# A change to a kernel

A Trainium2 kernel in raw Bass. Each change is traced through the code before it is run; then its result is given, and at the end why.

## The inputs

From the reference program:

~~~python
kernel_name = 'mk_xattn_ffn_d1_seqx_r2_7a18c0'
~~~

The reference program's inputs, by name, type and shape:

~~~text
x: float32 [16, 512, 512]
ctx_1024: float32 [16, 77, 512]
mask_Bx1xSxS2_ik0: int32 [16, 1, 512, 77]
L0_xattn_w_q: float32 [512, 512]
L0_xattn_b_q: float32 [512]
L0_xattn_w_k: float32 [512, 512]
L0_xattn_b_k: float32 [512]
L0_xattn_w_v: float32 [512, 512]
L0_xattn_b_v: float32 [512]
L0_xattn_w_out: float32 [512, 512]
L0_xattn_b_out: float32 [512]
L0_ffn_ln_gamma: float32 [512]
L0_ffn_ln_beta: float32 [512]
L0_ffn_fc1_q: int32 [512, 2048]
L0_ffn_fc1_scales: float32 [4, 2048]
L0_ffn_fc1_bias: float32 [2048]
L0_ffn_fc2_q: int32 [2048, 512]
L0_ffn_fc2_scales: float32 [16, 512]
L0_ffn_fc2_bias: float32 [512]
~~~

## The kernel

This version passes the check below. Parts that the changes do not touch are left out, as marked.

~~~python
from contextlib import ExitStack
import concourse.bass as bass
from concourse import mybir
F32 = mybir.dt.float32
F32R = mybir.dt.float32r
I32 = mybir.dt.int32
# ... lines 7 to 12 stand in the diff
BATCH, SEQ, DM = 16, 512, 512
KEYS = 77
HEADS, DK = 16, 32
FF = 2048
EPS = 1e-5
ZERO_POINT = 128.0
# ... lines 19 to 21 left out
KT = DM // P
HG = P // DK
GK = HG * KEYS
NF = FF // P
CUTS = (0, 103, 206, GK)
CTX = BATCH * KEYS
CHUNK_B = 4
CHUNK = CHUNK_B * KEYS
LAST = BATCH - 1
# ... lines 31 to 39 left out
def wait(eng, sem, value):
    if isinstance(value, int) and value <= 0:
        return
    eng.wait_ge(sem, value)
def by_parity(b, par):
    return b - par if par else b
def one(ap, b):
    return ap[b:b + 1] if isinstance(b, int) else ap[bass.ds(b, 1)]
def keys_and_values(nc, outer, ctxT, wT, b_k, b_v, k_dram, v_dram, w_q, w_o, k_diag, v_diag):
    ROWS = [(r, min(P, CTX - r)) for r in range(0, CTX, P)]
    NR = len(ROWS)
    NC = BATCH // CHUNK_B
    with ExitStack() as ctx:
        def sb(name, shape, dt=F32):
            return ctx.enter_context(nc.sbuf_tensor(name, shape, dt))
        def sem(name):
            return ctx.enter_context(nc.semaphore(name))
# ... lines 57 to 66 left out
        bank = [ctx.enter_context(nc.psum_tensor(f"kv_bank{i}", [P, 512], F32)) for i in range(4)]
        split_to = [w_k, w_v, w_q, w_o]
        factor = [1.0, 1.0, SCALE, 1.0]
        w_in = [sem(f"w_in{i}") for i in range(4)]
        c_in = [sem(f"ctx_in{i}") for i in range(NC)]
        bias_in = sem("kv_bias_in")
        w_hi, w_lo = sem("kv_w_hi"), sem("kv_w_lo")
        c_hi, c_lo = sem("ctx_hi"), sem("ctx_lo")
        full = sem("kv_full")
        k_hi, k_lo = sem("k_hi"), sem("k_lo")
        v_sum, v_hi, v_lo = sem("v_sum"), sem("v_hi"), sem("v_lo")
        k_kept = [sem(f"k_kept{i}") for i in range(2)]
        v_kept = [sem(f"v_kept{i}") for i in range(2)]
        block = ctx.enter_context(nc.Block())
        NK = NC * KT
        @block.sync
        def _(sp):
# ... lines 84 to 95 left out
            for c in range(2, NC):
                sp.wait_ge(c_lo, c - 1)
# ... lines 98 to 101 left out
            for n in range(NK):
                c, g = n // KT, n % KT
                sp.wait_ge(k_lo, n + 1)
                for part in (HI, LO):
                    sp.dma_start(
                        k_dram[c * CHUNK_B:(c + 1) * CHUNK_B, :, part, g, :].rearrange("b p k -> p b k").bitcast(F32),
                        k_out[n % 2][:, part, :].rearrange("p (b k) -> p b k", k=KEYS).bitcast(F32),
# ... lines 109 to 122 left out
        def _(act):
            def hi_w(i):
                act.wait_ge(w_in[i], 16)
                nc.scalar.activation(split_to[i][:, HI, :, :], raw[i % 2][:, :, :], ACT.Copy,
                                     scale=factor[i]).then_inc(w_hi, 1)
            def hi_ctx(c):
                act.wait_ge(c_in[c], 16)
                nc.scalar.activation(ctx_s[:, HI, :, c * CHUNK:(c + 1) * CHUNK], ctx_raw[c % 2][:, :, :],
                                     ACT.Copy).then_inc(c_hi, 1)
# ... lines 132 to 147 left out
            for r, (row, rows) in enumerate(ROWS):
# ... lines 149 to 151 left out
                nc.scalar.activation(v_out[r % 2][0:rows, HI, :], v32[r % 2][0:rows, :], ACT.Copy).then_inc(v_hi, 1)
        @block.vector
        def _(dve):
            def lo_w(i):
                dve.wait_ge(w_hi, i + 1)
                nc.vector.scalar_tensor_tensor(
                    out=split_to[i][:, LO, :, :], in0=raw[i % 2][:, :, :], scalar=factor[i],
                    in1=split_to[i][:, HI, :, :].bitcast(F32), op0=ALU.mult, op1=ALU.subtract).then_inc(w_lo, 1)
            def lo_ctx(c):
                dve.wait_ge(c_hi, c + 1)
                cols = slice(c * CHUNK, (c + 1) * CHUNK)
                nc.vector.tensor_tensor(ctx_s[:, LO, :, cols], ctx_raw[c % 2][:, :, :],
                                        ctx_s[:, HI, :, cols].bitcast(F32), ALU.subtract).then_inc(c_lo, 1)
# ... lines 165 to 170 left out
            for n in range(NK):
                g = n % KT
                dve.wait_ge(k_hi, n + 1)
                nc.vector.scalar_tensor_tensor(
                    out=k_out[n % 2][:, LO, :], in0=bank[n % 4][:, 0:CHUNK], scalar=bk[:, g:g + 1],
                    in1=k_out[n % 2][:, HI, :].bitcast(F32), op0=ALU.add, op1=ALU.subtract).then_inc(k_lo, 1)
                if n in (4, 8):
                    lo_w(1 + n // 4)
            def lo_v(r):
                rows = ROWS[r][1]
                dve.wait_ge(v_hi, r + 1)
                nc.vector.tensor_tensor(v_out[r % 2][0:rows, LO, :], v32[r % 2][0:rows, :],
                                        v_out[r % 2][0:rows, HI, :].bitcast(F32), ALU.subtract).then_inc(v_lo, 1)
            for r, (row, rows) in enumerate(ROWS):
                dve.wait_ge(full, NK + r + 1)
                wait(dve, v_lo, r - 1)
                nc.vector.tensor_tensor(v32[r % 2][0:rows, :], bank[(NK + r) % 4][0:rows, :], bv[0:rows, :],
                                        ALU.add).then_inc(v_sum, 1)
# ... lines 189 to 192 left out
        def _(pe):
            for n in range(NK):
# ... lines 195 to 197 left out
                if g == 0:
                    pe.wait_ge(c_lo, c + 1)
                if n >= 4:
                    pe.wait_ge(k_lo, n - 3)
                for i, (s, m) in enumerate(PASSES):
                    for k in range(KT):
                        mm = nc.tensor.matmul(bank[n % 4][:, 0:CHUNK], w_k[:, s, k, g * P:(g + 1) * P],
                                              ctx_s[:, m, k, c * CHUNK:(c + 1) * CHUNK],
                                              start=(i == 0 and k == 0), stop=(i == 2 and k == KT - 1))
                mm.then_inc(full, 1)
            pe.wait_ge(w_lo, 2)
            for r, (row, rows) in enumerate(ROWS):
# ... lines 210 to 213 left out
                for i, (s, m) in enumerate(PASSES):
                    for k in range(KT):
                        mm = nc.tensor.matmul(bank[(NK + r) % 4][0:rows, :], ctx_s[:, s, k, row:row + rows],
                                              w_v[:, m, k, :],
                                              start=(i == 0 and k == 0), stop=(i == 2 and k == KT - 1))
                mm.then_inc(full, 1)
# ... lines 220 to 241 left out
def attention(nc, x, mask, b_q, b_o, ident_dram, k_dram, v_dram, x2_dram, w_q, w_o, k_diag, v_diag):
    with ExitStack() as ctx:
        def sb(name, shape, dt=F32):
            return ctx.enter_context(nc.sbuf_tensor(name, shape, dt))
        def sem(name):
            return ctx.enter_context(nc.semaphore(name))
# ... lines 248 to 271 left out
        score = ctx.enter_context(nc.psum_tensor("score", [P, TT, 512], F32))
        work = [ctx.enter_context(nc.psum_tensor(f"work{i}", [P, 512], F32)) for i in range(2)]
        tbank = [ctx.enter_context(nc.psum_tensor(f"tbank{i}", [P, 512], F32)) for i in range(2)]
        const_in = sem("const_in")
        x_in = sem("x_in")
        mask_in, k_in, v_in = ([sem(f"{n}{i}") for i in range(2)] for n in ("mask_in", "k_in", "v_in"))
        res_in = [sem(f"res_in{t}") for t in range(TT)]
        x2_out = [sem(f"x2_out{t}") for t in range(TT)]
        half_set, ln_own, var_done, rstd_done, ln_done, xn_done = (
            sem(n) for n in ("half_set", "ln_own", "var_done", "rstd_done", "ln_done", "xn_done"))
        bias_done, res_ready = sem("bias_done"), sem("res_ready")
        work_full, work_free = sem("work_full"), sem("work_free")
        t_full, t_hi, t_lo = sem("t_full"), sem("t_hi"), sem("t_lo")
        x_hi, q_hi, a_hi = sem("x_hi"), sem("q_hi"), sem("a_hi")
        score_full, masked, peaked, bq_done = (sem(n) for n in ("score_full", "masked", "peaked", "bq_done"))
        exp_done, totalled, inverted, normed = (sem(n) for n in ("exp_done", "totalled", "inverted", "normed"))
        block = ctx.enter_context(nc.Block())
        def run(eng, start, body, end):
            start()
            body(0, 0)
            body(1, 1)
            with eng.Fori(1, BATCH // 2 - 1) as pair:
                body(pair * 2, 0)
                body(pair * 2 + 1, 1)
            body(BATCH - 2, 0)
            body(LAST, 1)
            end()
        def exists(b):
            return not isinstance(b, int) or 0 <= b < BATCH
        @block.sync
        def _(sp):
# ... lines 303 to 342 left out
            def start():
                load_x(0)
                sp.dma_start(ident[:, :], ident_dram).then_inc(const_in, 16)
                sp.dma_start(bq_in[:, :], b_q).then_inc(const_in, 16)
                sp.dma_start(bo[:, :], b_o.partition_broadcast(P)).then_inc(const_in, 16)
                load_mask(0, 0)
                load_k(0, 0)
                load_x(1)
                load_k(1, 1)
                load_mask(1, 1)
                load_v(0, 0)
            def body(b, par):
                load_res(b - 1, 0)
                load_x(b + 2)
                load_res(b - 1, 1)
                load_res(b - 1, 2)
                load_k(b + 2, par)
                store_x2(b - 2, 3)
                load_v(b + 1, 1 - par)
                load_res(b - 1, 3)
                load_mask(b + 2, par)
                for t in range(3):
                    store_x2(b - 1, t)
            def end():
                store_x2(LAST - 1, 3)
                for t in range(TT):
                    load_res(LAST, t)
                for t in range(TT):
                    store_x2(LAST, t)
                for t in range(TT):
                    sp.wait_ge(x2_out[t], 16 * BATCH)
            run(sp, start, body, end)
        @block.gpsimd
        def _(pool):
# ... lines 377 to 383 left out
            def add_bo(b, t):
                if exists(b):
                    pool.wait_ge(res_in[t], b * 16 + 16)
                    nc.gpsimd.tensor_tensor(res[:, t, :], res[:, t, :], bo[:, :], ALU.add).then_inc(res_ready, 1)
# ... lines 388 to 393 left out
            def start():
                nc.gpsimd.memset(minus_half[:, :], -0.5).then_inc(half_set, 1)
                pool.wait_ge(half_set, 1)
                finish_ln(0)
                finish_ln(1)
                norm(0, 0)
                pool.wait_ge(const_in, 48)
            def body(b, par):
                norm(b, 1)
                add_bo(b - 1, 0)
                norm(b, 2)
                add_bo(b - 1, 1)
                norm(b, 3)
                finish_ln(b + 2)
                add_bo(b - 1, 2)
                norm(b + 1, 0)
                add_bo(b - 1, 3)
            def end():
                for t in range(TT):
                    add_bo(LAST, t)
            run(pool, start, body, end)
        @block.scalar
        def _(act):
# ... lines 417 to 422 left out
            def x_his(b, k):
                if exists(b):
# ... lines 425 to 427 left out
                    nc.scalar.activation(xT[:, HI, k, :], tbank[bank_of(f"A{k}", b)][:, :],
                                         ACT.Copy).then_inc(x_hi, 1)
# ... lines 430 to 435 left out
            def t_his(b, g, t):
# ... lines 437 to 443 left out
                nc.scalar.activation(pT[0:n, g % 2, HI, t, :], tbank[bank_of(f"T{g}{t}", b)][0:n, :],
                                     ACT.Copy).then_inc(t_hi, 1)
            def exps(b, g, t):
                if exists(b):
                    if t == 0:
                        act.wait_ge(peaked, b * KT + (g + 1))
# ... lines 450 to 455 left out
            def a_his(b, par, g):
                if exists(b):
# ... lines 458 to 460 left out
                    nc.scalar.activation(aT[:, par, HI, g, :], work[bank_of(f"V{g}", b)][:, :],
                                         ACT.Copy).then_inc(a_hi, 1)
            def start():
                make_xn(0, range(TT))
                for k in range(KT):
                    x_his(0, k)
                act.wait_ge(bq_done, 1)
                for g in range(KT):
                    q_his(0, g)
                make_xn(1, range(TT))
                for t in range(TT):
                    exps(0, 0, t)
                for k in range(KT):
                    x_his(1, k)
                for t in range(TT):
                    exps(0, 1, t)
            def body(b, par):
                for g in range(KT):
                    eb, eg = (b, g + 2) if g < 2 else (b + 1, g - 2)
                    t_his(b, g, 0)
                    t_his(b, g, 1)
                    exps(eb, eg, 0)
                    exps(eb, eg, 1)
                    t_his(b, g, 2)
                    exps(eb, eg, 2)
                    q_his(b + 1, g)
                    if g == 2:
                        make_xn(b + 2, (0, 1))
                    exps(eb, eg, 3)
                    if g == 2:
                        make_xn(b + 2, (2, 3))
                    if g == 3:
                        for k in range(KT):
                            x_his(b + 2, k)
                    if g == 0:
                        a_his(b - 1, 1 - par, 3)
                    else:
                        a_his(b, par, g - 1)
            def end():
                a_his(LAST, 1, 3)
            run(act, start, body, end)
        @block.vector
        def _(dve):
# ... lines 504 to 510 left out
            def layernorm(b):
                if exists(b):
# ... lines 513 to 517 left out
                    nc.vector.tensor_scalar(var_eps[:, :], mv[:, :, 1], EPS, None, ALU.add).then_inc(var_done, 1)
# ... lines 519 to 524 left out
            def x_los(b, k):
                if exists(b):
                    dve.wait_ge(x_hi, b * KT + (k + 1))
                    nc.vector.tensor_tensor(xT[:, LO, k, :], tbank[bank_of(f"A{k}", b)][:, :],
                                            xT[:, HI, k, :].bitcast(F32), ALU.subtract).then_inc(t_lo, 1)
            def q_los(b, g):
                if exists(b):
                    dve.wait_ge(q_hi, b * KT + (g + 1))
                    nc.vector.scalar_tensor_tensor(
                        out=qT[:, g % 2, LO, :], in0=work[bank_of(f"Q{g}", b)][:, :], scalar=bq[:, g:g + 1],
                        in1=qT[:, g % 2, HI, :].bitcast(F32), op0=ALU.add, op1=ALU.subtract).then_inc(work_free, 1)
            def t_los(b, g, t):
                n = CUTS[t + 1] - CUTS[t]
                dve.wait_ge(t_hi, (b * KT + g) * 3 + (t + 1))
                nc.vector.tensor_tensor(pT[0:n, g % 2, LO, t, :], tbank[bank_of(f"T{g}{t}", b)][0:n, :],
                                        pT[0:n, g % 2, HI, t, :].bitcast(F32), ALU.subtract).then_inc(t_lo, 1)
            def a_los(b, par, g):
                if exists(b):
                    dve.wait_ge(a_hi, b * KT + (g + 1))
                    nc.vector.tensor_tensor(aT[:, par, LO, g, :], work[bank_of(f"V{g}", b)][:, :],
                                            aT[:, par, HI, g, :].bitcast(F32), ALU.subtract).then_inc(work_free, 1)
            def mask_scores(b, par, g):
                if exists(b):
# ... lines 548 to 552 left out
                    nc.vector.tensor_tensor(
# ... lines 554 to 556 left out
                        ALU.add).then_inc(masked, 1)
            def by_head(g):
                return prob[:, g, :, :].rearrange("p t (h k) -> p (t h) k", k=KEYS)
            def peaks(b, g):
                if exists(b):
                    dve.wait_ge(masked, b * KT + (g + 1))
                    nc.vector.tensor_reduce(neg_peak[:, g, :], by_head(g), AX.X, ALU.max,
                                            negate=True).then_inc(peaked, 1)
            def totals(b, g):
                if exists(b):
                    dve.wait_ge(exp_done, b * KT + (g + 1))
                    nc.vector.tensor_reduce(total[:, g, :], by_head(g), AX.X, ALU.add).then_inc(totalled, 1)
                    dve.wait_ge(totalled, b * KT + (g + 1))
                    nc.vector.reciprocal(inv[:, g, :], total[:, g, :]).then_inc(inverted, 1)
            def project(b, t):
                if exists(b):
                    dve.wait_ge(work_full, ordinal(f"O{t}", b) + 1)
                    dve.wait_ge(res_ready, b * TT + (t + 1))
                    nc.vector.tensor_tensor(res[:, t, :], work[bank_of(f"O{t}", b)][:, :], res[:, t, :],
                                            ALU.add).then_inc(work_free, 1)
            def start():
                nc.vector.memset(carrier[:, 0:1], 0.0)
                token_stats(0, range(TT))
                layernorm(0)
                dve.wait_ge(const_in, 48)
                nc.vector.tensor_scalar(bq[:, :], bq_in[:, :], SCALE, None, ALU.mult).then_inc(bq_done, 1)
                make_bias(0, 0)
                for k in range(KT):
                    x_los(0, k)
                dve.wait_ge(bq_done, 1)
                q_los(0, 0)
                q_los(0, 1)
                mask_scores(0, 0, 0)
                q_los(0, 2)
                peaks(0, 0)
                mask_scores(0, 0, 1)
                q_los(0, 3)
                token_stats(1, range(TT))
                layernorm(1)
                peaks(0, 1)
                mask_scores(0, 0, 2)
                peaks(0, 2)
                for k in range(KT):
                    x_los(1, k)
                totals(0, 0)
                totals(0, 1)
            def body(b, par):
                for g in range(KT):
                    t_los(b, g, 0)
                    t_los(b, g, 1)
                    if g == 0:
                        mask_scores(b, par, 3)
                    else:
                        mask_scores(b + 1, 1 - par, g - 1)
                    t_los(b, g, 2)
                    if g == 0:
                        peaks(b, 3)
                    else:
                        peaks(b + 1, g - 1)
                    q_los(b + 1, g)
                    if g == 3:
                        x_los(b + 2, 0)
                        x_los(b + 2, 1)
                    if g == 0:
                        project(b - 2, 3)
                        make_bias(b + 1, 1 - par)
                        token_stats(b + 2, (0, 1))
                        totals(b, 2)
                        a_los(b - 1, 1 - par, 3)
                    else:
                        project(b - 1, g - 1)
                        if g == 1:
                            token_stats(b + 2, (2, 3))
                            totals(b, 3)
                            layernorm(b + 2)
                        else:
                            totals(b + 1, g - 2)
                        if g == 3:
                            x_los(b + 2, 2)
                            x_los(b + 2, 3)
                        a_los(b, par, g - 1)
            def end():
                project(LAST - 1, 3)
                a_los(LAST, 1, 3)
                for t in range(TT):
                    project(LAST, t)
            run(dve, start, body, end)
        @block.tensor
        def _(pe):
# ... lines 646 to 651 left out
            def transpose_x(b, k):
                if exists(b):
# ... lines 654 to 656 left out
                    for t in range(TT):
                        mm = nc.tensor.transpose(to[:, t * P:(t + 1) * P], x_sb[:, t, k * P:(k + 1) * P],
                                                 ident[:, :])
                    mm.then_inc(t_full, 1)
            def queries(b, g):
                if exists(b):
# ... lines 663 to 665 left out
                    for i, (s, m) in enumerate(PASSES):
                        for k in range(KT):
                            mm = nc.tensor.matmul(to[:, :], w_q[:, s, k, g * P:(g + 1) * P], xT[:, m, k, :],
                                                  start=(i == 0 and k == 0), stop=(i == 2 and k == KT - 1))
                    mm.then_inc(work_full, 1)
            def scores(b, par, g):
                if exists(b):
# ... lines 673 to 676 left out
                    for t in range(TT):
                        for i, (s, m) in enumerate(PASSES):
                            mm = nc.tensor.matmul(score[:, t, 0:GK], qT[:, g % 2, s, t * P:(t + 1) * P],
                                                  k_diag[:, par, m * KT + g, :], start=(i == 0), stop=(i == 2))
                    mm.then_inc(score_full, 1)
            def transpose_p(b, g, t):
# ... lines 683 to 685 left out
                for tt in range(TT):
                    mm = nc.tensor.transpose(to[0:CUTS[t + 1] - CUTS[t], tt * P:(tt + 1) * P],
                                             prob[:, g, tt, CUTS[t]:CUTS[t + 1]], ident[:, :])
                mm.then_inc(t_full, 1)
            def weigh_values(b, par, g):
                if exists(b):
# ... lines 692 to 695 left out
                    for t in range(3):
                        n = CUTS[t + 1] - CUTS[t]
                        for i, (s, m) in enumerate(PASSES):
                            mm = nc.tensor.matmul(to[:, :], v_diag[0:n, par, t, s * KT + g, :],
                                                  pT[0:n, g % 2, m, t, :],
                                                  start=(t == 0 and i == 0), stop=(t == 2 and i == 2))
                    mm.then_inc(work_full, 1)
            def project(b, par, t):
                if exists(b):
# ... lines 705 to 707 left out
                    for i, (s, m) in enumerate(PASSES):
                        for g in range(KT):
                            mm = nc.tensor.matmul(to[:, :], aT[:, par, s, g, t * P:(t + 1) * P], w_o[:, m, g, :],
                                                  start=(i == 0 and g == 0), stop=(i == 2 and g == KT - 1))
                    mm.then_inc(work_full, 1)
            def start():
                pe.wait_ge(const_in, 48)
                for k in range(KT):
                    transpose_x(0, k)
                queries(0, 0)
                queries(0, 1)
                scores(0, 0, 0)
                queries(0, 2)
                scores(0, 0, 1)
                queries(0, 3)
                scores(0, 0, 2)
                for k in range(KT):
                    transpose_x(1, k)
            def body(b, par):
                for g in range(KT):
                    transpose_p(b, g, 0)
                    transpose_p(b, g, 1)
                    if g == 0:
                        scores(b, par, 3)
                    else:
                        scores(b + 1, 1 - par, g - 1)
                    transpose_p(b, g, 2)
                    queries(b + 1, g)
                    if g == 0:
                        project(b - 2, par, 3)
                        weigh_values(b - 1, 1 - par, 3)
                    else:
                        if g == 3:
                            transpose_x(b + 2, 0)
                            transpose_x(b + 2, 1)
                        project(b - 1, 1 - par, g - 1)
                        if g == 3:
                            transpose_x(b + 2, 2)
                            transpose_x(b + 2, 3)
                        weigh_values(b, par, g - 1)
            def end():
                project(LAST - 1, 0, 3)
                weigh_values(LAST, 1, 3)
                for t in range(TT):
                    project(LAST, 1, t)
            run(pe, start, body, end)
def feed_forward(nc, x2_dram, out, ident_dram, gamma, beta, q1, s1, b1, q2, s2, b2):
    with ExitStack() as ctx:
        def sb(name, shape, dt=F32):
            return ctx.enter_context(nc.sbuf_tensor(name, shape, dt))
        def sem(name):
# ... lines 759 to 770 stand in the diff
        b1_col = sb("b1_col", [P, NF])
        b2_half = sb("b2_half", [P, DM])
        x2 = sb("x2", [P, 2, TT, DM])
        h = sb("h", [P, TT, DM])
        h_f = sb("h_f", [P, 2, SEQ])
        stats, mv = sb("stats3", [P, TT, 6]), sb("mv3", [P, TT, 2])
# ... lines 777 to 779 left out
        h_scale, h_shift = rstds[:, 1, :], sb("h_shift", [P, TT])
        u_scale, u_shift = sb("u_scale", [P, TT]), sb("u_shift", [P, TT])
        y = sb("y", [P, 2, SEQ])
        th = sb("th", [P, 2, SEQ])
        a = sb("a", [P, 2, 2, SEQ], F32R)
        acc = ctx.enter_context(nc.psum_tensor("acc", [P, TT, 512], F32))
# ... lines 786 to 792 stand in the diff
            sem(n) for n in ("half_set3", "ln_own3", "var_done3", "rstd_done3", "ln_done3"))
        h_done, r_done, res_done = sem("h_done"), sem("r_done"), sem("res_done")
        h_full, h_scaled, h_hi, h_lo = sem("h_full"), sem("h_scaled"), sem("h_hi"), sem("h_lo")
        g_full, y_begun, added, th_done, a_done, a_hi, a_lo = (
            sem(n) for n in ("g_full", "y_begun", "added", "th_done", "a_done", "a_hi3", "a_lo3"))
        f2_done, acc_full, out_ready = sem("f2_done"), sem("acc_full"), sem("out_ready")
        block = ctx.enter_context(nc.Block())
        AHEAD = 2
# ... lines 801 to 803 left out
        NEXT_H = {10: 0, 11: 1, 12: 2, 13: 3}
        NEXT_RES = {12: (0, 1), 13: (2, 3)}
        H_EARLY = (0, 1)
        def run(eng, start, body, end):
            start()
            body(0, 0)
            body(1, 1)
            with eng.Fori(1, BATCH // 2 - 1) as pair:
                body(pair * 2, 0)
                body(pair * 2 + 1, 1)
            body(BATCH - 2, 0)
            body(LAST, 1)
            end()
        def exists(b):
            return not isinstance(b, int) or 0 <= b < BATCH
        def first(b):
            return isinstance(b, int) and b == 0
        def back(b, f, steps):
            return (b, f - steps) if f >= steps else (b - 1, f - steps + NF)
        @block.sync
        def _(sp):
# ... lines 825 to 836 left out
            def load_w(f):
                if f >= LOADS:
                    sp.wait_ge(w2_lo, f - LOADS + 1)
                cols = slice(f * P, (f + 1) * P)
                sp.dma_start(w1_codes[:, :, cols], q1.rearrange("(k p) n -> p k n", p=P)[:, :, cols]
                             ).then_inc(w_in[f % LOADS], 16)
                sp.dma_start(w2_codes[:, LO, f, :], q2[cols, :]).then_inc(w_in[f % LOADS], 16)
                sp.dma_start(w2_f[:, HI, f, :], s2[f, :].partition_broadcast(P)).then_inc(w_in[f % LOADS], 16)
            def start():
                load_x2(0, 0)
                load_w(0)
                for to, of in ((ident, ident_dram), (gam, gamma), (bet, beta), (b1_col, b1)):
                    sp.dma_start(to[:, :], of).then_inc(const_in, 16)
                sp.dma_start(s1_col[:, :, :], s1).then_inc(const_in, 16)
                load_w(1)
                sp.dma_start(b2_half[:, :], b2.partition_broadcast(P)).then_inc(const_in, 16)
                load_w(2)
                load_x2(1, 1)
                for f in range(3, NF):
                    load_w(f)
            def body(b, par):
                if not first(b):
                    store(b - 1, 1 - par)
                    load_x2(b + 1, 1 - par)
            def end():
                store(LAST, 1)
                for i in range(2):
                    sp.wait_ge(out_kept[i], 8 * TT * BATCH)
            run(sp, start, body, end)
        @block.gpsimd
        def _(pool):
            def residual(b, par):
                if exists(b):
                    for t in range(TT):
                        pool.wait_ge(r_done, b * TT + (t + 1))
                        nc.gpsimd.tensor_tensor(x2[:, par, t, :], x2[:, par, t, :], b2_half[:, :],
                                                ALU.add).then_inc(res_done, 1)
            def finish_ln(b):
                if exists(b):
# ... lines 876 to 878 left out
                                            ALU.pow).then_inc(rstd_done, 1)
                    pool.wait_ge(rstd_done, b + 1)
                    nc.gpsimd.tensor_tensor(h_shift[:, :], neg_mean[:, :], h_scale, ALU.mult).then_inc(ln_done, 1)
                    nc.gpsimd.tensor_tensor(u_shift[:, :], neg_mean[:, :], rstds[:, 0, :], ALU.mult).then_inc(ln_done, 1)
                    nc.gpsimd.tensor_scalar(u_scale[:, :], rstds[:, 0, :], 1.0, None, ALU.add).then_inc(ln_done, 1)
# ... lines 884 to 895 stand in the diff
                        pool.wait_ge(h_hi, b * KT + (k + 1))
                        nc.gpsimd.tensor_tensor(hT[par][:, LO, k, :], h_f[:, k % 2, :],
                                                hT[par][:, HI, k, :].bitcast(F32), ALU.subtract).then_inc(h_lo, 1)
            def start():
                nc.gpsimd.memset(minus_half[:, :, :], -0.5).then_inc(half_set, 1)
# ... lines 901 to 922 stand in the diff
            def make_h(b, par, tiles):
                if exists(b):
                    if tiles[0] == 0:
                        act.wait_ge(ln_done, b * 3 + 3)
                        if exists(b - 1):
                            act.wait_ge(h_full, b * KT)
                    for t in tiles:
                        nc.scalar.activation(h[:, t, :], x2[:, par, t, :], ACT.Identity,
                                             scale=rstds[:, 1, t:t + 1], bias=h_shift[:, t:t + 1]).then_inc(h_done, 1)
            def make_r(b, par, tiles):
                if exists(b):
                    for t in tiles:
# ... lines 935 to 937 left out
            def h_his(b, par, k):
                if exists(b):
                    act.wait_ge(h_full, b * KT + (k + 1))
                    wait(act, h_lo, b * KT + (k - 1))
                    nc.scalar.activation(h_f[:, k % 2, :], g_bank[k][:, :], ACT.Identity,
                                         scale=gam[:, k:k + 1], bias=bet[:, k:k + 1]).then_inc(h_scaled, 1)
                    act.wait_ge(h_scaled, b * KT + (k + 1))
                    if k == 0 and exists(b - 2):
# ... lines 946 to 951 stand in the diff
            def begin(b, f):
                n = b * NF + f
                act.wait_ge(g_full, n * KT + 1)
                wait(act, a_lo, n - 1)
                nc.scalar.activation(y[:, f % 2, :], g_bank[0][:, :], ACT.Identity, scale=s1_col[:, 0, f:f + 1],
                                     bias=b1_col[:, f:f + 1]).then_inc(y_begun, 1)
            def tanh(b, f):
                if exists(b):
                    act.wait_ge(added, (b * NF + (f + 1)) * ADDS)
                    nc.scalar.activation(th[:, f % 2, :], y[:, f % 2, :], ACT.Tanh, scale=0.5).then_inc(th_done, 1)
            def a_his(b, f):
                if exists(b):
                    n = b * NF + f
                    act.wait_ge(a_done, n + 1)
                    wait(act, f2_done, n - 1)
                    nc.scalar.activation(a[:, f % 2, HI, :], y[:, f % 2, :], ACT.Copy).then_inc(a_hi, 1)
            def start():
                act.wait_ge(const_in, 96)
                make_h(0, 0, range(TT))
                split_w(0)
                for k in range(KT):
                    h_his(0, 0, k)
                split_w(1)
                make_r(0, 0, range(TT))
            def body(b, par):
                for f in range(NF):
                    if f - 1 in NEXT_H and NEXT_H[f - 1] not in H_EARLY:
                        h_his(b + 1, 1 - par, NEXT_H[f - 1])
                    begin(b, f)
                    tanh(*back(b, f, 1))
                    a_his(*back(b, f, 1))
                    if f in NEXT_H and NEXT_H[f] in H_EARLY:
                        h_his(b + 1, 1 - par, NEXT_H[f])
                    if first(b) and f + AHEAD < NF:
                        split_w(f + AHEAD)
                    if f in NEXT_ROWS:
                        make_h(b + 1, 1 - par, NEXT_ROWS[f])
                    if f in NEXT_RES:
                        make_r(b + 1, 1 - par, NEXT_RES[f])
            def end():
                tanh(LAST, NF - 1)
                a_his(LAST, NF - 1)
            run(act, start, body, end)
        @block.vector
        def _(dve):
            def token_stats(b, par, tiles):
                if exists(b):
                    if tiles[0] == 0:
                        dve.wait_ge(x2_in[par], by_parity(b, par) * 8 + 16)
                        wait(dve, ln_done, b * 3)
                    for t in tiles:
                        nc.vector.bn_stats(stats[:, t, :], x2[:, par, t, :]).then_inc(own, 1)
            def layernorms(b):
                if exists(b):
# ... lines 1006 to 1011 left out
                    nc.vector.tensor_scalar(var_eps[:, 0, :], var, EPS, None, ALU.add).then_inc(var_done, 1)
                    nc.vector.tensor_scalar(var_eps[:, 1, :], var, 1.0 + EPS, EPS * EPS,
                                            ALU.mult, ALU.add).then_inc(var_done, 1)
                    nc.vector.tensor_scalar(neg_mean[:, :], mean, -1.0, None, ALU.mult).then_inc(var_done, 1)
            def split_w(f):
                dve.wait_ge(w2_hi, f + 1)
# ... lines 1018 to 1023 stand in the diff
                if k == 1:
                    dve.wait_ge(y_begun, n + 1)
                else:
                    dve.wait_ge(added, n * ADDS + (k - 1))
                nc.vector.scalar_tensor_tensor(out=y[:, f % 2, :], in0=g_bank[k][:, :], scalar=s1_col[:, k, f:f + 1],
                                               in1=y[:, f % 2, :], op0=ALU.mult, op1=ALU.add).then_inc(added, 1)
            def activate(b, f):
                if exists(b):
                    dve.wait_ge(th_done, b * NF + (f + 1))
                    nc.vector.scalar_tensor_tensor(out=y[:, f % 2, :], in0=th[:, f % 2, :], scalar=1.0,
                                                   in1=y[:, f % 2, :], op0=ALU.add, op1=ALU.mult).then_inc(a_done, 1)
            def a_los(b, f):
                if exists(b):
                    dve.wait_ge(a_hi, b * NF + (f + 1))
                    nc.vector.tensor_tensor(a[:, f % 2, LO, :], y[:, f % 2, :], a[:, f % 2, HI, :].bitcast(F32),
                                            ALU.subtract).then_inc(a_lo, 1)
            def outputs(b, par, tiles):
                if exists(b):
                    for t in tiles:
                        if t < TT - 1:
                            dve.wait_ge(acc_full, b * (TT - 1) + (t + 1))
                        else:
                            dve.wait_ge(f2_done, b * NF + NF)
                        dve.wait_ge(res_done, b * TT + (t + 1))
                        nc.vector.tensor_tensor(x2[:, par, t, :], acc[:, t, :], x2[:, par, t, :],
                                                ALU.add).then_inc(out_ready, 1)
            def start():
                nc.vector.memset(carrier[:, 0:1], 0.0)
                dve.wait_ge(const_in, 96)
# ... lines 1053 to 1060 stand in the diff
                        outputs(b - 1, 1 - par, (2,))
                    add_group(b, f, 1)
                    if f == 2:
                        outputs(b - 1, 1 - par, (3,))
                    activate(*back(b, f, 1))
                    add_group(b, f, 2)
                    if f == 1:
                        outputs(b - 1, 1 - par, (0,))
                    a_los(*back(b, f, 1))
                    if f == 1:
# ... lines 1071 to 1077 stand in the diff
                        layernorms(b + 1)
            def end():
                activate(LAST, NF - 1)
                a_los(LAST, NF - 1)
                outputs(LAST, 1, range(TT))
            run(dve, start, body, end)
        @block.tensor
        def _(pe):
            def transpose_h(b, k):
                if exists(b):
                    if k == 0:
                        pe.wait_ge(h_done, b * TT + TT)
                    for t in range(TT):
                        mm = nc.tensor.transpose(g_bank[k][:, t * P:(t + 1) * P], h[:, t, k * P:(k + 1) * P],
                                                 ident[:, :])
                    mm.then_inc(h_full, 1)
            def group_used(b, f, k):
                if k == 0:
# ... lines 1096 to 1114 stand in the diff
                n = b * NF + f
                pe.wait_ge(a_lo, n + 1)
                if first(b):
                    pe.wait_ge(w2_lo, f + 1)
                for t in range(TT):
                    if f == 0 and exists(b - 1):
                        pe.wait_ge(out_ready, b * TT + (t - 3))
                    for i, (s, m) in enumerate(PASSES):
                        mm = nc.tensor.matmul(acc[:, t, :], a[:, f % 2, s, t * P:(t + 1) * P], w2[:, m, f, :],
                                              start=(f == 0 and i == 0), stop=(f == NF - 1 and i == 2))
                    if f == NF - 1 and t < TT - 1:
                        mm.then_inc(acc_full, 1)
                mm.then_inc(f2_done, 1)
            def next_h(b, f):
                if exists(b + 1):
                    group_used(b, f, NEXT_H[f])
                    transpose_h(b + 1, NEXT_H[f])
            def start():
# ... lines 1133 to 1150 stand in the diff
    v_dram = nc.dram_tensor("v_kept_dram", (CTX, 2 * DM), F32R, kind="Internal").ap()
    x2_dram = nc.dram_tensor("x2_kept_dram", (BATCH, SEQ, DM), F32, kind="Internal").ap()
    with ExitStack() as ctx:
        w_q = ctx.enter_context(nc.sbuf_tensor("w_q", [P, 2, KT, DM], F32R))
        w_o = ctx.enter_context(nc.sbuf_tensor("w_o", [P, 2, KT, DM], F32R))
        k_diag = ctx.enter_context(nc.sbuf_tensor("k_diag", [P, 2, 2 * KT, GK], F32R))
        v_diag = ctx.enter_context(nc.sbuf_tensor("v_diag", [P, 2, 3, 2 * KT, P], F32R))
# ... lines 1158 to 1160 left out
def kernel(x, ctx_1024, mask_Bx1xSxS2_ik0, L0_xattn_w_q, L0_xattn_b_q, L0_xattn_w_k, L0_xattn_b_k, L0_xattn_w_v,
# ... lines 1162 to 1168 left out
    arrays = {
        "x": x,
        "ctxT": np.asarray(ctx_1024).reshape(CTX, DM).T,
        "mask": np.asarray(mask_Bx1xSxS2_ik0).reshape(BATCH, SEQ, KEYS),
# ... lines 1173 to 1184 left out
        "fc1_scales": np.asarray(L0_ffn_fc1_scales).reshape(KT, NF, P).transpose(2, 0, 1),
# ... lines 1186 to 1196 left out
    out = nc.dram_tensor("out_x", (BATCH, SEQ, DM), F32, kind="ExternalOutput").ap()
    xattn_ffn(nc, *args, out)
    return run_bass_kernel_spmd(nc, [given], core_ids=[0]).results[0]["out_x"]
~~~

## The check

Each version is built for the chip and then run in the instruction-level simulator with its race detector on. The run must end, and the outputs must be finite and agree with the reference within bounds. A version can fail by a data race, a semaphore race, a deadlock, NaN or inf, wrong values, a read of memory that it has not written, or a refusal by the build. The simulator fills memory that was never written with NaN and refuses most reads of bytes that still belong to an earlier tile.

## Change 1, to the kernel above

~~~diff
--- before.py
+++ after.py
@@ -7,6 +7,7 @@
 ALU = mybir.AluOpType
 ACT = mybir.ActivationFunctionType
 AX = mybir.AxisListType
+RMAX = bass.bass_isa.ReduceOp.max
 P = 128
 HI, LO = 0, 1
 PASSES = ((HI, HI), (HI, LO), (LO, HI))
@@ -759,12 +760,17 @@
             return ctx.enter_context(nc.semaphore(name))
         ident = sb("ident3", [P, P])
         w1_at = nc.sbuf_base
-        w1 = sb("w1", [P, KT, FF], F32R)
+        w1_lo = sb("w1_lo", [P, KT, FF], F32R)
         w1_codes = nc.alloc_sbuf_tensor_at("w1_codes", [P, KT, FF], I32, offset=w1_at)
+        w1_f = nc.alloc_sbuf_tensor_at("w1_f", [P, KT, FF], F32, offset=w1_at)
         w2_at = nc.sbuf_base
         w2 = sb("w2", [P, 2, NF, DM], F32R)
         w2_codes = nc.alloc_sbuf_tensor_at("w2_codes", [P, 2, NF, DM], I32, offset=w2_at)
         w2_f = nc.alloc_sbuf_tensor_at("w2_f", [P, 2, NF, DM], F32, offset=w2_at)
+        w1_hi = sb("w1_hi", [P, KT, FF], F32R)
+        lo_peak = sb("lo_peak", [P, NF * KT])
+        row_peak, any_peak = sb("row_peak", [P, 1]), sb("any_peak", [P, 1])
+        lo_used = sb("lo_used", [P, 1], I32)
         hT = [sb(f"hT{i}", [P, 2, KT, SEQ], F32R) for i in range(2)]
         gam, bet = sb("gamma_col", [P, KT]), sb("beta_col", [P, KT])
         s1_col = sb("s1_col", [P, KT, NF])
@@ -786,7 +792,10 @@
         g_bank = [ctx.enter_context(nc.psum_tensor(f"g_bank{k}", [P, 512], F32)) for k in range(KT)]
         const_in, b2_done = sem("const_in3"), sem("b2_done")
         w_in = [sem(f"w_in3_{i}") for i in range(LOADS)]
-        w1_done, q_f, w_f, w2_hi, w2_lo = (sem(n) for n in ("w1_done", "q_f", "w_f", "w2_hi", "w2_lo"))
+        c_f, q_f, w_f, w2_hi, w2_lo = (sem(n) for n in ("c_f", "q_f", "w_f", "w2_hi", "w2_lo"))
+        c_hi, c_lo, peaked, all_peaked, lo_known = (
+            sem(n) for n in ("c_hi", "c_lo", "lo_peaked", "lo_all_peaked", "lo_known"))
+        any_peaked = sem("lo_any_peaked")
         x2_in = [sem(f"x2_in{i}") for i in range(2)]
         out_kept = [sem(f"out_kept{i}") for i in range(2)]
         half_set, own, var_done, rstd_done, ln_done = (
@@ -884,12 +893,17 @@
             def dequantise(f):
                 cols = slice(f * P, (f + 1) * P)
                 pool.wait_ge(w_in[f % LOADS], 48 * (f // LOADS + 1))
-                nc.gpsimd.tensor_scalar(w1[:, :, cols], w1_codes[:, :, cols], -ZERO_POINT, None,
-                                        ALU.add).then_inc(w1_done, 1)
+                nc.gpsimd.tensor_scalar(w1_f[:, :, cols], w1_codes[:, :, cols], -ZERO_POINT, None,
+                                        ALU.add).then_inc(c_f, 1)
                 w = w2_f[:, LO, f, :]
                 nc.gpsimd.tensor_scalar(w, w2_codes[:, LO, f, :], -ZERO_POINT, None, ALU.add).then_inc(q_f, 1)
                 pool.wait_ge(q_f, f + 1)
                 nc.gpsimd.tensor_tensor(w, w, w2_f[:, HI, f, :], ALU.mult).then_inc(w_f, 1)
+            def code_lo(f):
+                cols = slice(f * P, (f + 1) * P)
+                pool.wait_ge(c_hi, f + 1)
+                nc.gpsimd.tensor_tensor(w1_lo[:, :, cols], w1_f[:, :, cols], w1_hi[:, :, cols].bitcast(F32),
+                                        ALU.subtract).then_inc(c_lo, 1)
             def h_los(b, par):
                 if exists(b):
                     for k in range(KT):
@@ -901,22 +915,27 @@
                 pool.wait_ge(half_set, 1)
                 finish_ln(0)
                 dequantise(0)
+                code_lo(0)
                 h_los(0, 0)
                 dequantise(1)
+                code_lo(1)
                 pool.wait_ge(b2_done, 1)
             def body(b, par):
                 if first(b):
-                    for f in range(AHEAD, 2 * AHEAD):
+                    for f in range(AHEAD, NF):
                         dequantise(f)
-                    residual(0, 0)
-                    for f in range(2 * AHEAD, NF):
-                        dequantise(f)
+                        code_lo(f)
+                        if f == 2 * AHEAD:
+                            residual(0, 0)
                         if f == AHEAD + min(NEXT_ROWS):
                             finish_ln(1)
                 else:
                     finish_ln(b + 1)
                 h_los(b + 1, 1 - par)
                 residual(b + 1, 1 - par)
+                if first(b):
+                    pool.wait_ge(all_peaked, 1)
+                    nc.gpsimd.partition_all_reduce(any_peak[:, :], row_peak[:, :], P, RMAX).then_inc(any_peaked, 1)
             run(pool, start, body, lambda: None)
         @block.scalar
         def _(act):
@@ -946,6 +965,9 @@
                         act.wait_ge(g_full, (b - 1) * (NF * KT))
                     nc.scalar.activation(hT[par][:, HI, k, :], h_f[:, k % 2, :], ACT.Copy).then_inc(h_hi, 1)
             def split_w(f):
+                act.wait_ge(c_f, f + 1)
+                cols = slice(f * P, (f + 1) * P)
+                nc.scalar.activation(w1_hi[:, :, cols], w1_f[:, :, cols], ACT.Copy).then_inc(c_hi, 1)
                 act.wait_ge(w_f, f + 1)
                 nc.scalar.activation(w2[:, HI, f, :], w2_f[:, LO, f, :], ACT.Copy,
                                      scale=0.25).then_inc(w2_hi, 1)
@@ -1018,6 +1040,17 @@
                 nc.vector.scalar_tensor_tensor(out=w2[:, LO, f, :], in0=w2_f[:, LO, f, :], scalar=0.25,
                                                in1=w2[:, HI, f, :].bitcast(F32),
                                                op0=ALU.mult, op1=ALU.subtract).then_inc(w2_lo, 1)
+            def peak_of_lo(f):
+                dve.wait_ge(c_lo, f + 1)
+                nc.vector.tensor_reduce(lo_peak[:, f * KT:(f + 1) * KT],
+                                        w1_lo[:, :, f * P:(f + 1) * P].bitcast(F32), AX.X, ALU.max,
+                                        apply_absolute_value=True).then_inc(peaked, 1)
+            def gather_peaks():
+                dve.wait_ge(peaked, NF)
+                nc.vector.tensor_reduce(row_peak[:, :], lo_peak[:, :], AX.X, ALU.max).then_inc(all_peaked, 1)
+            def know_lo():
+                dve.wait_ge(any_peaked, 1)
+                nc.vector.tensor_scalar(lo_used[:, :], any_peak[:, :], 0.0, None, ALU.not_equal).then_inc(lo_known, 1)
             def add_group(b, f, k):
                 n = b * NF + f
                 dve.wait_ge(g_full, n * KT + (k + 1))
@@ -1053,8 +1086,9 @@
                 token_stats(0, 0, range(TT))
                 layernorms(0)
                 nc.vector.tensor_scalar(b2_half[:, :], b2_half[:, :], 0.5, None, ALU.mult).then_inc(b2_done, 1)
-                split_w(0)
-                split_w(1)
+                for f in range(AHEAD):
+                    split_w(f)
+                    peak_of_lo(f)
             def body(b, par):
                 for f in range(NF):
                     if f == 2:
@@ -1071,7 +1105,12 @@
                         outputs(b - 1, 1 - par, (1,))
                     if first(b) and f + AHEAD < NF:
                         split_w(f + AHEAD)
+                        peak_of_lo(f + AHEAD)
                     add_group(b, f, 3)
+                    if first(b) and f == NF - AHEAD:
+                        gather_peaks()
+                    if first(b) and f == NF - 1:
+                        know_lo()
                     if f in NEXT_STATS:
                         token_stats(b + 1, 1 - par, (NEXT_STATS[f],))
                     if f == max(NEXT_STATS):
@@ -1096,19 +1135,22 @@
                     wait(pe, y_begun, b * NF + (f + 1))
                 else:
                     wait(pe, added, (b * NF + f) * ADDS + k)
-            def fc1(b, par, f):
+            def fc1(b, par, f, lo):
                 if f == 0:
                     pe.wait_ge(h_lo, b * KT + KT)
                 if first(b):
-                    pe.wait_ge(w1_done, f + 1)
+                    pe.wait_ge(c_lo, f + 1)
+                cols = slice(f * P, (f + 1) * P)
                 for k in range(KT):
                     group_used(*back(b, f, 1), k)
                     if f and NEXT_H.get(f - 1) == k and exists(b + 1):
                         pe.wait_ge(h_scaled, (b + 1) * KT + (k + 1))
-                    for part in (HI, LO):
-                        mm = nc.tensor.matmul(g_bank[k][:, :], w1[:, k, f * P:(f + 1) * P], hT[par][:, part, k, :],
-                                              start=(part == HI), stop=(part == LO))
-                    mm.then_inc(g_full, 1)
+                    nc.tensor.matmul(g_bank[k][:, :], w1_hi[:, k, cols], hT[par][:, HI, k, :], start=True, stop=False)
+                    if lo:
+                        nc.tensor.matmul(g_bank[k][:, :], w1_lo[:, k, cols], hT[par][:, HI, k, :],
+                                         start=False, stop=False)
+                    nc.tensor.matmul(g_bank[k][:, :], w1_hi[:, k, cols], hT[par][:, LO, k, :],
+                                     start=False, stop=True).then_inc(g_full, 1)
             def fc2(b, f):
                 if not exists(b):
                     return
@@ -1133,18 +1175,31 @@
                 pe.wait_ge(const_in, 96)
                 for k in range(KT):
                     transpose_h(0, k)
-            def body(b, par):
+            def body(b, par, lo):
                 for f in range(NF):
-                    fc1(b, par, f)
+                    fc1(b, par, f, lo)
                     if f in NEXT_H and NEXT_H[f] in H_EARLY:
                         next_h(b, f)
                     fc2(*back(b, f, 2))
                     if f in NEXT_H and NEXT_H[f] not in H_EARLY:
                         next_h(b, f)
-            def end():
+            def others(lo):
+                body(1, 1, lo)
+                with pe.Fori(1, BATCH // 2 - 1) as pair:
+                    body(pair * 2, 0, lo)
+                    body(pair * 2 + 1, 1, lo)
+                body(BATCH - 2, 0, lo)
+                body(LAST, 1, lo)
                 fc2(LAST, NF - 2)
                 fc2(LAST, NF - 1)
-            run(pe, start, body, end)
+            start()
+            body(0, 0, True)
+            pe.wait_ge(lo_known, 1)
+            used = pe.value_load(lo_used[0:1, 0:1], min_val=0, max_val=1)
+            with pe.If(used != 0):
+                others(True)
+            with pe.Else():
+                others(False)
 def xattn_ffn(nc, x, ctxT, mask, wqT, b_q, wkT, b_k, wvT, b_v, woT, b_o, ident, gamma, beta, q1, s1, b1, q2, s2, b2,
               out):
     k_dram = nc.dram_tensor("k_kept_dram", (BATCH, P, 2, KT, KEYS), F32R, kind="Internal").ap()
~~~

### Trace

1. The diff, hunk by hunk.
 - Header: `RMAX` is a new name for a reduce op.
 - Allocations: `w1` becomes `w1_lo`, aliased by `w1_codes` and the new `w1_f`. New buffers are `w1_hi` (32 KiB per partition), `lo_peak`, `row_peak`, `any_peak`, `lo_used`.
 - Semaphores: `w1_done` goes. `c_f`, `c_hi`, `c_lo`, `peaked`, `all_peaked`, `any_peaked`, `lo_known` come.
 - Pool: `dequantise` writes `w1_f`, and a new `code_lo(f)` waits on `c_hi`. The start and the first body are reordered, and a `partition_all_reduce` is added.
 - Scalar: `split_w` now begins with a `c_f` wait and a write of `w1_hi` that increments `c_hi`.
 - Vector: `peak_of_lo`, `gather_peaks`, `know_lo`, and their places in start and body.
 - Tensor: `fc1` uses `w1_hi` and optionally `w1_lo`; the batches after 0 sit in both arms of an `If`.

2. Space. The large buffers per partition are: `w1_lo` 32768, `w2` 65536, `w1_hi` 32768, the two `hT` 32768, `x2` 16384, `h` 8192, `h_f`, `y` and `th` 4096 each, `a` 8192, `b2_half` 2048, `ident3` 512. The sum is 211456. Small named buffers: `gam` and `bet` 32, `s1_col` 256, `b1_col` 64, stats and `mv` 128, the three shift and scale columns 48, `lo_peak` 256, three single columns 12. That makes 212252. The Trainium skill (SBUF) gives 224 KiB less 16 KiB, or about 208 KiB, leaving a few hundred bytes. Lines 777 to 779, which hold `carrier`, `var_eps` and the like, are left out, as are any remaining outer allocations. The total cannot be closed; a refusal is possible but not shown.

3. Data order of the in-place rewrite. Does anything read `w1_f` after `code_lo` turns it into `w1_lo`? The DMA fills the codes, `w_in` reaches 48, Pool writes `w1_f` and raises `c_f`. Scalar waits `c_f, f + 1`, reads `w1_f`, writes `w1_hi`, raises `c_hi`. Pool waits `c_hi, f + 1`, then subtracts in place, same element to same element, and raises `c_lo`. PE waits `c_lo, f + 1`, which carries `w1_hi` as well. The only other reader, `peak_of_lo`, also waits `c_lo`. All operands are in SBUF, so Pool touches no PSUM. No race is printed here.

4. Start, run by hand. Pool: `finish_ln(0)`, `dequantise(0)`, `code_lo(0)` waiting for `c_hi` 1. Scalar: `make_h(0,...)`, which needs only `finish_ln(0)`, then `split_w(0)`, which gives `c_hi` 1 after `c_f` 1 and `w_f` 1. Scalar then runs `h_his(0,0,k)`; k=2 needs `h_lo` 1 and k=3 needs 2, supplied by Pool's `h_los(0, 0)` after `code_lo(0)`. Then `split_w(1)` takes `c_f` 2 from `dequantise(1)`, and `code_lo(1)` follows. DVE's `split_w(0)`, `peak_of_lo(0)`, `split_w(1)`, `peak_of_lo(1)` are fed in the same order. `h_lo` stands at 4 after this. The start completes.

5. First body, early and middle trips. At Scalar's f=0, `begin` needs `g_full` 1; PE's `fc1` has `c_lo` 1 and `h_lo` 4. Then `split_w(2)` takes `c_f` 3 from Pool, which is at f=2, and raises `c_hi` 3 for `code_lo(2)`. So Pool's trip f completes only after Scalar's `split_w(f)`, which lies in Scalar's trip f−2. `residual(0,0)` at Pool's f=4 needs `r_done` 4, issued in Scalar's start. `finish_ln(1)` stands at f = 2 + min(NEXT_ROWS), after a `code_lo` whose `split_w` precedes `make_h` in Scalar's trip min(NEXT_ROWS). The values of NEXT_ROWS and NEXT_STATS are left out; DVE was already tied to Scalar there through `w2_hi`. Nothing printed shows a stop so far.

6. Last trips. Pool's new loop is `for f in range(AHEAD, NF)`, each trip `dequantise(f)` and `code_lo(f)`, f from 2 to 15. Only after all of it comes `h_los(b + 1, 1 - par)`, that is `h_los(1, 1)`. The last `code_lo(15)` waits for `c_hi` 16. Question: can Scalar reach `split_w(15)` without any output of `h_los(1, 1)`?
 - `split_w(f + AHEAD)` with `AHEAD = 2` gives `split_w(15)` at Scalar's f=13, after that trip's `begin`.
 - The first statement of a Scalar trip is `if f - 1 in NEXT_H and NEXT_H[f - 1] not in H_EARLY: h_his(...)`.
 - `NEXT_H = {10: 0, 11: 1, 12: 2, 13: 3}` and `H_EARLY = (0, 1)`. At f=10 and f=11 the early calls `h_his(1,1,0)` and `h_his(1,1,1)` run; they need `h_lo` 3 and 4, already there.
 - At f=13, `NEXT_H[12]` is 2, so `h_his(1, 1, 2)` comes first.
 - It holds `wait(act, h_lo, b * KT + (k - 1))`, which is 1·4 + 1 = 5.

7. Who can make `h_lo` 5? Its only printed increment is in `h_los`, one per k. Batch 0 gave 4. The fifth is `h_los(1,1)` k=0, behind `code_lo(15)` on Pool. Scalar waits for `h_lo` 5 and stands before `split_w(15)`; Pool waits for `c_hi` 16, raised only by `split_w(15)`. Here `c_hi` is 15, since `split_w(14)` ran at f=12. The waits close on each other. Both engines are strict FIFO by the Trainium skill (TensorE and PSUM pages), and the wait stands in each stream ahead of what the other needs.

8. Could the wait be skipped? `wait` returns early only for an int at or below 0; 5 is not. `first(b)` holds for the literal `body(0, 0)`, and `exists(1)` is true. In the old body, Pool's `dequantise(15)` waited only on `w_in`, whose load depends on earlier `w2_lo` counts, so Pool passed on to `h_los` without Scalar's f=13. The added `pool.wait_ge(c_hi, f + 1)` makes the cycle, on every schedule.

9. Remaining places.
 - `gather_peaks` at f=14 needs `peaked` 16, reached at f=13 on DVE if the run got there; DVE would itself hang in `split_w(15)` on `w2_hi` 16.
 - The all-reduce needs `all_peaked` and is ordered by it.
 - `lo_used` is loaded after `lo_known`, with values 0 or 1.
 - In `fc1`, each bank opens with `start=True`, closes with `stop=True`, and the last matmul raises `g_full` once, as the count needs.
 - The signature of `partition_all_reduce` and raw `If` on the tensor queue are matters on which the Trainium skill does not say.

10. Weighing. The certain fault is the cycle of steps 6 and 7, met in batch 0 near f=13, before any output of batch 0 is complete. A build refusal for space stays possible because a few hundred bytes must hold unseen small buffers, but nothing printed exceeds the limit. The forecast is a hang, with Scalar on `h_lo` 5 and Pool on `c_hi` 16.

Verdict before the run: it deadlocks (chance of passing: 3 in 100).

### Result

The version deadlocked.

~~~text
DeadlockException: Deadlock detected!
simulate(): machine quiescent with 34 timeline(s) still parked — deadlock:
  core 0 I-5176: parked on SemWait { wait: SyncWait { sync_type: semaphore, id: 205, ant_name: Some("out_ready"), wait_mode: sem_ge_imm, wait_value: Some(1), wait_reg: None }, receive_overhead_ns: 0 }
  core 0 I-5457: parked on SemWait { wait: SyncWait { sync_type: semaphore, id: 174, ant_name: Some("c_hi"), wait_mode: sem_ge_imm, wait_value: Some(16), wait_reg: None }, receive_overhead_ns: 35 }
  core 0 I-5822: parked on SemWait { wait: SyncWait { sync_type: semaphore, id: 195, ant_name: Some("h_lo"), wait_mode: sem_ge_imm, wait_value: Some(5), wait_reg: None }, receive_overhead_ns: 8 }
[cut]
~~~

## Trying a fix

Steps 6 and 7 found this cycle: I-5457 on `c_hi` 16 is Pool's `code_lo(15)`, I-5822 on `h_lo` 5 is Scalar's `h_his(1, 1, 2)`. The repair must issue `split_w(15)` before that wait; the list is cut, so other parked lines stay unread.

~~~diff
--- before.py
+++ after.py
@@ -998,4 +998,6 @@
             def body(b, par):
                 for f in range(NF):
+                    if first(b) and f + AHEAD < NF:
+                        split_w(f + AHEAD)
                     if f - 1 in NEXT_H and NEXT_H[f - 1] not in H_EARLY:
                         h_his(b + 1, 1 - par, NEXT_H[f - 1])
@@ -1005,6 +1007,4 @@
                     if f in NEXT_H and NEXT_H[f] in H_EARLY:
                         h_his(b + 1, 1 - par, NEXT_H[f])
-                    if first(b) and f + AHEAD < NF:
-                        split_w(f + AHEAD)
                     if f in NEXT_ROWS:
                         make_h(b + 1, 1 - par, NEXT_ROWS[f])
~~~

At f=13 Scalar now raises `c_hi` 16 before it waits for `h_lo` 5. Pool has already issued `dequantise(15)`, so `split_w(15)` has its inputs; `code_lo(15)` then ends and `h_los(1, 1)` follows. Counts and space are unchanged. Each split now precedes its trip's `begin`, and Pool's feed asks only for earlier trips. The peak reduction and the tensor queue's `If`, unreached before, could hide a second fault. Chance of passing: 83 in 100.

The patched version passed the check.

The run confirms the cure (not run on a chip): the cycle is gone and no second fault showed. It gives up starting `begin` ahead of `split_w` on f=0 to 13, where only f=13 needed it. "The repair must issue `split_w(15)` before that wait" is too strong: running the first `h_los(1, 1)` tile before `code_lo(15)` would also break the cycle. "Pool has already issued `dequantise(15)`" holds for the parked run only; in the patched order `split_w(15)` may have to wait for it, on `c_f` 16 and `w_f` 16. "Asks only for earlier trips" rested on left-out LOADS, NEXT_ROWS and NEXT_STATS.

## Why change 1 failed

The rule comes from the code: two in-order streams hang when each waits for an increment that the other issues later. Before the change Pool ran ahead, since `dequantise(f)` waited on its load and on its own `q_f`, not on Scalar's `split_w(f)`, so the late `h_los` was harmless. The load did wait, through `w2_lo`, on an earlier split. A chip would hang too (not run), since the skill pages make both queues strict FIFO.

The trace in hindsight. The forecast was right, by the right cause; steps 6 and 7 decided it. Step 4 is false in "`c_hi` 1 after `c_f` 1 and `w_f` 1": `split_w` raises `c_hi` before its `w_f` wait. Step 8 is false in "waited only on `w_in`": it also waits `q_f`, which Pool itself raises. Step 9 is false in "DVE would itself hang in `split_w(15)` on `w2_hi` 16": `add_group(0, 13, 1)` comes earlier and waits `y_begun` 14, which `begin(0, 13)` never raises. The space doubt of step 2 rested on left-out lines; the program was built and simulated, so space was not refused. Step 5 left NEXT_ROWS and NEXT_STATS open. Step 9 also left the all-reduce and the tensor queue's `If` open; the patched version passed with both.

To carry over. When one engine's stream gains a wait on another engine's increment, check whether that other engine, before it issues the increment, waits, directly or through a third engine, on work the first engine issues only after the new wait: later in a loop or, as here, after it.
